# Expert (MoE) stage: sixteen group buffers laid over the weight-loading slots, and a longer software pipeline across the tensor, scalar and vector engines

A Trainium2 kernel in raw Bass, reviewed for correctness before it was run.

## The reference

~~~python
import numpy as np
import jax
import jax.numpy as jnp
def _softmax(x, axis=-1):
    return jax.nn.softmax(x, axis=axis)
def _gelu(x):
    return jax.nn.gelu(x, approximate=True)
def _silu(x):
    return jax.nn.silu(x)
def _sigmoid(x):
    return jax.nn.sigmoid(x)
def _layernorm(x, axis=-1, eps=1e-05):
    m = jnp.mean(x, axis=axis, keepdims=True)
    v = jnp.var(x, axis=axis, keepdims=True)
    return (x - m) / jnp.sqrt(v + eps)
def _scatter_add(tgt, idx, src, axis=0):
    return tgt.at[idx].add(src)
def _segment_sum(src, seg, n):
    return jax.ops.segment_sum(src, seg, n)
kernel_name = 'mk_xattn_ffn_d1_seqx_r4_7cbf67'
def setup_inputs(seed: int=0):
    np.random.seed(seed)
    _w = jnp.asarray
    def _rec_inputs():
        import jax
        import jax.numpy as jnp
        _rk = jax.random.key(seed)
        x = -0.0002928 + 1 * jax.random.normal(jax.random.fold_in(_rk, 1), (32, 256, 256), jnp.float32)
        _lenS = 256 - jax.random.randint(jax.random.fold_in(_rk, 7), (32,), 0, max(1, 256 // 4) + 1, jnp.int32)
        _lenS2 = 256 - jax.random.randint(jax.random.fold_in(_rk, 8), (32,), 0, max(1, 256 // 4) + 1, jnp.int32)
        _ctx_1024P = jax.random.normal(jax.random.fold_in(_rk, 11), (32, 16, 256), jnp.float32)
        _ctx_1024c = jax.random.dirichlet(jax.random.fold_in(_rk, 511), 0.3 * jnp.ones((16,), jnp.float32), (32, 256))
        _ctx_1024t = jnp.einsum('bsk,bkd->bsd', _ctx_1024c, _ctx_1024P)
        _ctx_1024t = _ctx_1024t * jax.lax.rsqrt(jnp.mean(jnp.square(_ctx_1024t)) + 1e-12) * 0.953939
        ctx_1024 = -1.39393e-06 + 0.999914 * (_ctx_1024t + 0.3 * jax.random.normal(jax.random.fold_in(_rk, 611), (32, 256, 256), jnp.float32))
        return (x, ctx_1024)
    x, ctx_1024 = _rec_inputs()
    def _L0_xattn_setup():
        import jax, jax.numpy as jnp
        import numpy as np
        B, N, QD, CD, H, DH = (2, 512, 256, 256, 8, 64)
        INNER = H * DH
        SCALE = DH ** (-0.5)
        def _split_heads(t):
            b, n, _ = t.shape
            return t.reshape(b, n, H, DH).transpose(0, 2, 1, 3)
        key = jax.random.key(seed)
        ks = jax.random.split(key, 11)
        s = lambda fan: 1.0 / np.sqrt(fan)
        return {'x': jax.random.normal(ks[0], (B, N, QD), jnp.float32), 'context': jax.random.normal(ks[1], (B, N, CD), jnp.float32), 'Wq1': jax.random.normal(ks[2], (QD, INNER), jnp.float32) * s(QD), 'Wk1': jax.random.normal(ks[3], (QD, INNER), jnp.float32) * s(QD), 'Wv1': jax.random.normal(ks[4], (QD, INNER), jnp.float32) * s(QD), 'Wq2': jax.random.normal(ks[5], (CD, INNER), jnp.float32) * s(CD), 'Wk2': jax.random.normal(ks[6], (CD, INNER), jnp.float32) * s(CD), 'Wv2': jax.random.normal(ks[7], (CD, INNER), jnp.float32) * s(CD), 'alpha_attn': jnp.zeros((), jnp.float32), 'Wout': jax.random.normal(ks[8], (INNER, QD), jnp.float32) * s(INNER), 'bout': jnp.zeros((QD,), jnp.float32)}
    _L0_xattn_all = _L0_xattn_setup()
    _L0_xattn_in = {k: v for k, v in _L0_xattn_all.items() if k in ('Wq1', 'Wk1', 'Wv1', 'Wq2', 'Wk2', 'Wv2', 'alpha_attn', 'Wout', 'bout')}
    del _L0_xattn_all
    def _L0_ffn_setup():
        import jax, jax.numpy as jnp
        import numpy as np
        N_EXPERTS = 16
        TOP_K = 4
        HIDDEN = 256
        INTER = 128
        B, S = (2, 256)
        key = jax.random.key(seed)
        k1, k2, k3, k4, k5 = jax.random.split(key, 5)
        return {'hidden_states': jax.random.normal(k1, (B, S, HIDDEN), dtype=jnp.float32), 'gate_w': jax.random.normal(k2, (N_EXPERTS, HIDDEN), dtype=jnp.float32) * 0.02, 'w1': jax.random.normal(k3, (N_EXPERTS, HIDDEN, INTER), dtype=jnp.float32) * 0.02, 'w3': jax.random.normal(k4, (N_EXPERTS, HIDDEN, INTER), dtype=jnp.float32) * 0.02, 'w2': jax.random.normal(k5, (N_EXPERTS, INTER, HIDDEN), dtype=jnp.float32) * 0.02}
    _L0_ffn_all = _L0_ffn_setup()
    _L0_ffn_in = {k: v for k, v in _L0_ffn_all.items() if k in ('gate_w', 'w1', 'w3', 'w2')}
    del _L0_ffn_all
    return {'x': x, 'ctx_1024': ctx_1024, 'L0_xattn_Wq1': _L0_xattn_in['Wq1'], 'L0_xattn_Wk1': _L0_xattn_in['Wk1'], 'L0_xattn_Wv1': _L0_xattn_in['Wv1'], 'L0_xattn_Wq2': _L0_xattn_in['Wq2'], 'L0_xattn_Wk2': _L0_xattn_in['Wk2'], 'L0_xattn_Wv2': _L0_xattn_in['Wv2'], 'L0_xattn_alpha_attn': _L0_xattn_in['alpha_attn'], 'L0_xattn_Wout': _L0_xattn_in['Wout'], 'L0_xattn_bout': _L0_xattn_in['bout'], 'L0_ffn_gate_w': _L0_ffn_in['gate_w'], 'L0_ffn_w1': _L0_ffn_in['w1'], 'L0_ffn_w3': _L0_ffn_in['w3'], 'L0_ffn_w2': _L0_ffn_in['w2']}
def reference(x, ctx_1024, L0_xattn_Wq1, L0_xattn_Wk1, L0_xattn_Wv1, L0_xattn_Wq2, L0_xattn_Wk2, L0_xattn_Wv2, L0_xattn_alpha_attn, L0_xattn_Wout, L0_xattn_bout, L0_ffn_gate_w, L0_ffn_w1, L0_ffn_w3, L0_ffn_w2):
    import jax
    import jax.numpy as jnp
    def _L0_xattn_ref(x, context, Wq1, Wk1, Wv1, Wq2, Wk2, Wv2, alpha_attn, Wout, bout):
        import jax, jax.numpy as jnp
        import numpy as np
        B, N, QD, CD, H, DH = (2, 512, 256, 256, 8, 64)
        INNER = H * DH
        SCALE = DH ** (-0.5)
        def _split_heads(t):
            b, n, _ = t.shape
            return t.reshape(b, n, H, DH).transpose(0, 2, 1, 3)
        q1 = _split_heads(x @ Wq1)
        k1 = _split_heads(x @ Wk1)
        v1 = _split_heads(x @ Wv1)
        q2 = _split_heads(context @ Wq2)
        k2 = _split_heads(context @ Wk2)
        v2 = _split_heads(context @ Wv2)
        sim1 = jnp.einsum('bhid,bhjd->bhij', q2, k1) * SCALE
        attn1 = jax.nn.softmax(sim1, axis=-1)
        out1 = jnp.einsum('bhij,bhjd->bhid', attn1, v1)
        sim2 = jnp.einsum('bhid,bhjd->bhij', q1, k2) * SCALE
        attn2 = jax.nn.softmax(sim2, axis=-1)
        out2 = jnp.einsum('bhij,bhjd->bhid', attn2, v2)
        alpha = jax.nn.sigmoid(alpha_attn)
        out = out1 * alpha + out2 * (1.0 - alpha)
        out = out.transpose(0, 2, 1, 3).reshape(out.shape[0], out.shape[2], INNER)
        return out @ Wout + bout
    def _L0_ffn_ref(hidden_states, gate_w, w1, w3, w2):
        import jax, jax.numpy as jnp
        import numpy as np
        N_EXPERTS = 16
        TOP_K = 4
        HIDDEN = 256
        INTER = 128
        B, S = (2, 256)
        b, s, h = hidden_states.shape
        x = hidden_states.reshape(-1, h)
        logits = jnp.einsum('th,eh->te', x, gate_w)
        probs = jax.nn.softmax(logits, axis=-1)
        topk_w, topk_idx = jax.lax.top_k(probs, TOP_K)
        topk_w = topk_w / jnp.sum(topk_w, axis=-1, keepdims=True)
        one_hot = (topk_idx[..., None] == jnp.arange(N_EXPERTS)).astype(topk_w.dtype)
        scores = jnp.einsum('tk,tke->te', topk_w, one_hot)
        g = jnp.einsum('th,ehi->tei', x, w1)
        u = jnp.einsum('th,ehi->tei', x, w3)
        act = jax.nn.silu(g) * u
        expert_out = jnp.einsum('tei,eih->teh', act, w2)
        out = jnp.einsum('teh,te->th', expert_out, scores)
        return out.reshape(b, s, h)
    x = x + _L0_xattn_ref(_layernorm(x, axis=-1), ctx_1024, L0_xattn_Wq1, L0_xattn_Wk1, L0_xattn_Wv1, L0_xattn_Wq2, L0_xattn_Wk2, L0_xattn_Wv2, L0_xattn_alpha_attn, L0_xattn_Wout, L0_xattn_bout)
    x = x + _L0_ffn_ref(_layernorm(x, axis=-1), L0_ffn_gate_w, L0_ffn_w1, L0_ffn_w3, L0_ffn_w2)
    return x
_drawn_inputs = setup_inputs
def setup_inputs(seed=0):
    import zlib
    import numpy as np
    out = dict(_drawn_inputs(seed))
    spreads = {'L0_xattn_bout': (0.0, 0.1)}
    factors = {'L0_ffn_gate_w': 8.0, 'L0_ffn_w1': 8.0, 'L0_ffn_w3': 8.0, 'L0_ffn_w2': 8.0}
    for name, (base, spread) in spreads.items():
        noise = np.random.default_rng([zlib.crc32(name.encode()), seed]).standard_normal(out[name].shape)
        drawn = base * np.exp(spread * noise) if base else spread * noise
        out[name] = jnp.asarray(drawn.astype(out[name].dtype))
    for name, factor in factors.items():
        out[name] = (out[name] * factor).astype(out[name].dtype)
    return out
~~~

## The kernel before

This version passed the check below.

Parts that the change does not touch are left out, as marked.

~~~python
import math
from contextlib import ExitStack
import concourse.bass as bass
from concourse import mybir
F32 = mybir.dt.float32
F32R = mybir.dt.float32r
U32 = mybir.dt.uint32
I32 = mybir.dt.int32
BF16 = mybir.dt.bfloat16
ALU = mybir.AluOpType
ACT = mybir.ActivationFunctionType
AX = mybir.AxisListType
P = 128
TOP_K = 4
EPS = 1e-5
HEAD_DIM = 64
def wait_alone(eng, sem, count):
    eng.wait_ge(sem, count)
    eng.nop(nofuse=True)
def flat(ap):
    names = " ".join("abcd"[:len(ap.shape) - 1])
    return ap.rearrange(f"p {names} -> p ({names})")
def spread(ap, axis, shape):
    return ap.unsqueeze(axis).to_broadcast(shape)
def wait(eng, sem, count):
    if isinstance(count, int) and count <= 0:
        return
    eng.wait_ge(sem, count)
def xattn_moe_kernel(nc, x, ctx, Wq1, Wk1, Wv1, Wq2, Wk2, Wv2, alpha_attn, Wout, bout,
                     gate_w, w1, w3, w2, out):
    B, S, D = x.shape
    INNER = Wq1.shape[1]
    E, _, I = w1.shape
    KT = D // P
    ST = S // P
    PAIRS = INNER // P
    STEPS = 2 * PAIRS
    PROJS = 6 * INNER * KT // 512
    LOWS = PROJS * 2 // 3
    SCALE = HEAD_DIM ** -0.5
    TOKENS = B * S
    TT = TOKENS // P
    GROUP = 2 * P
    REGION = TOKENS + GROUP
    ROW = D + 4
    GROUPS = TOKENS * TOP_K // GROUP + E
    MOST = TOKENS // GROUP
    DUMP = TOKENS * TOP_K
    PIECE = KT * INNER
    LOADS = 8
    TC = -(-GROUPS // P)
    assert S == 2 * P and D == 2 * P and INNER == 4 * P and I == P and B >= 4 and B % 4 == 0
    assert math.frexp(SCALE)[0] == 0.5
    assert GROUPS % LOADS == 0 and GROUPS >= 3 * LOADS
    ROUTER_STEPS = 20
    x_rows = nc.dram_tensor("x_rows", [E * REGION + E * GROUP, ROW], F32, kind="Internal").ap()
    y_rows = nc.dram_tensor("y_rows", [DUMP + 2 * E * GROUP, D], F32, kind="Internal").ap()
    mid_rows = nc.dram_tensor("mid_rows", [TOKENS, D], F32, kind="Internal").ap()
    group_table = nc.dram_tensor("group_table", [2, TC * P], I32, kind="Internal").ap()
    with ExitStack() as stack:
        def sb(name, shape, dt=F32, stack=stack):
            return stack.enter_context(nc.sbuf_tensor(name, shape, dt))
        def ps(name, shape, dt=F32, stack=stack):
            return stack.enter_context(nc.psum_tensor(name, shape, dt))
        def sem(name):
            return stack.enter_context(nc.semaphore(name))
        PROJ = [Wq2, Wk2, Wv2, Wk1, Wq1, Wv1]
        wgu_hi = sb("wgu_hi", [P, E, KT, 2, I], F32R)
        wdn_hi = sb("wdn_hi", [P, E, D], F32R)
        wgate = sb("wgate", [P, KT, 2, E], F32R)
        wout = sb("wout", [P, PAIRS, D])
        bias = sb("bias", [P, D])
# ... lines 73 to 112 left out
            lexp = small("lexp", [P, ST, E])
            lsum = small("lsum", [P, ST, E])
            pexp = small("pexp", [P, ST, E])
            top = small("top", [P, ST, 8])
            topi = small("topi", [P, ST, 8], U32)
            topf = small("topf", [P, ST, TOP_K])
            tsum = small("tsum", [P, ST])
            trec = small("trec", [P, ST])
            onehot = small("onehot", [P, ST, TOP_K, E])
            chosen = small("chosen", [P, ST, E])
            chosen_b = small("chosen_b", [P, ST, E], BF16)
            place = small("place", [P, ST, E])
            slotf = small("slotf", [P, ST, TOP_K])
            slot_i = small("slot_i", [P, ST, TOP_K], I32)
        with ExitStack() as later:
            late_slots = [sb(f"late_slot{i}", [P, PIECE], stack=later)[:, :] for i in range(E // 2 + E // 4)]
            wgu_lo = sb("wgu_lo", [P, E, KT, 2, I], F32R, later)
            wdn_lo = sb("wdn_lo", [P, E, D], F32R, later)
            wgu = [wgu_hi, wgu_lo]
            wdn = [wdn_hi, wdn_lo]
            xg = [sb(f"xg{i}", [P, 2, ROW], stack=later) for i in range(LOADS)]
            xgT = [[sb(f"xgT_hi{i}", [P, 2, KT, P], F32R, later), sb(f"xgT_lo{i}", [P, 2, KT, P], F32R, later)]
                   for i in range(2)]
            gated = [sb(f"gated{i}", [P, 2, I], stack=later) for i in range(2)]
            actT = [[sb(f"actT_hi{i}", [P, 2, P], F32R, later), sb(f"actT_lo{i}", [P, 2, P], F32R, later)]
                    for i in range(2)]
            y_out = [sb(f"y_out{i}", [P, 2, D], stack=later) for i in range(4)]
            plan = lambda name, shape, dt=F32: sb(name, shape, dt, later)
            count = plan("count", [P, E])
            over = plan("over", [P, E, MOST])
            ngroups = plan("ngroups", [P, E])
            trin = plan("trin", [P, E, E])
            ends = plan("ends", [P, E])
            past = plan("past", [P, TC, E])
            pastn = plan("pastn", [P, TC, E])
            texp = plan("texp", [P, TC])
            tstart = plan("tstart", [P, TC])
            trow = plan("trow", [P, TC])
            table = plan("table", [P, 2, TC], I32)
            base_i = plan("base_i", [P, E], I32)
        with ExitStack() as last:
            y_in = [sb(f"y_in{i}", [P, ST, TOP_K, D], stack=last) for i in range(4)]
            z = [sb(f"z{i}", [P, ST, D], stack=last) for i in range(4)]
        with ExitStack() as a:
            p_s = ps("p_s", [P, 4, 2 * S], stack=a)
            p_pt = ps("p_pt", [P, 2, 2 * S], stack=a)
            p_av = ps("p_av", [P, 2 * S], stack=a)
            p_x = ps("p_x", [P, 2 * S], stack=a)
        p_xt = ps("p_xt", [P, 2, 2, KT, P])
        p_gu = ps("p_gu", [P, 2, 2, 2 * I])
# ... lines 163 to 169 left out
        LATE_SLOTS = len(late_slots)
# ... lines 171 to 212 left out
        EARLY = len(PROJ)
        QUERIES = (0, 4)
        LOAD_ORDER = (0, 1, 4, 3, 5, 2)
# ... lines 216 to 228 left out
        MIDDLE = len(middle)
# ... lines 230 to 236 left out
        LATE = len(late)
# ... lines 238 to 243 left out
        N_CONST = 3
        EARLY_BEFORE = {0: (0, 1, 2), 3: (3,), 2: (4,), 8: (5,)}
        MIDDLE_BEFORE = {0: {9: 0, 10: 1, 1: 2, 4: 3}, 1: {3: 8, 8: 9, 9: 10, 1: 11}}
        MIDDLE_STEPS = {3: 4, 4: 5, 5: 6, 6: 7}
        assert EARLY == 6 and MIDDLE == 12 and STEPS == 8
        ORDER = (0, 3, 2, 8, 6, 9, 10, 11, 1, 7, 4, 5)
        LOW_ORDER = tuple(n for n in ORDER if n not in (4, 5, 10, 11))
# ... lines 251 to 261 left out
        def stage_a(eng, body):
# ... lines 263 to 269 left out
            body(B + 1, False, False, False, True)
        def stage_b(eng, body, before=0, after=3):
            for j in range(-before, LOADS):
                body(j, j % LOADS)
# ... lines 274 to 276 left out
            for j in range(GROUPS - LOADS, GROUPS + after):
                body(j, j % LOADS)
        def exists(j):
            return not isinstance(j, int) or 0 <= j < GROUPS
        def pad(eng, row, n, groups):
            to = x_rows[bass.ds(row, groups * GROUP), :].rearrange("(n p) d -> p n d", p=P)
            eng.dma_start(to[:, :, 0:D], spread(bias[:, :], 1, [P, 2 * groups, D])).then_inc(pads_sent, 16)
            eng.dma_start(to[:, :, D:D + 1].bitcast(I32), flat(pad_target[:, n:n + groups, :]).unsqueeze(2),
                          allow_slow_non_contiguous=True).then_inc(pads_sent, 16)
        def pad_experts(eng, experts):
            for e in experts:
                row = eng.value_load(base_i[0:1, e:e + 1], min_val=e * REGION, max_val=e * REGION + TOKENS)
                pad(eng, row, e, 1)
        @block.sync
        def _(sp):
# ... lines 292 to 295 left out
            def load_piece(pieces, n, arrivals):
                for dst, src in pieces[n][1]:
                    sp.dma_start(dst, src).then_inc(arrivals[n % len(arrivals)], 16)
            for n in range(EARLY):
                if n == 4:
# ... lines 301 to 328 left out
            sp.wait_ge(outp_done, B)
            for n in range(LATE):
                load_piece(late, n, late_in)
            iteration(B, False, True)
            sp.wait_ge(plan_step, 15)
            sp.dma_start(group_table.rearrange("v (c p) -> p v c", p=P), table[:, :, :],
                         allow_slow_non_contiguous=True).then_inc(table_out, 16)
            pad_experts(sp, range(0, E, 2))
            sp.wait_ge(table_out, 16)
            sp.dma_start(table_row[:, :, :], group_table.rearrange("(a v) n -> a v n", a=1)).then_inc(table_in, 16)
            sp.wait_ge(rows_sent, 16 * ST * TOP_K * B)
            sp.wait_ge(pads_sent, 32 * (E + 1))
            sp.wait_ge(table_in, 16)
            def load_group(j, r):
                row = sp.value_load(table_row[0:1, 0, bass.ds(j, 1)], min_val=0, max_val=E * REGION + (E - 1) * GROUP)
                sp.dma_start(xg[r][:, :, 0:D + 1],
                             x_rows[bass.ds(row, GROUP), 0:D + 1].rearrange("(n p) d -> p n d", p=P)).then_inc(xg_in[r], 16)
            for r in range(LOADS):
                load_group(r, r)
            with sp.Fori(1, GROUPS // LOADS) as q:
                for r in range(LOADS):
                    wait_alone(sp, xg_t, LOADS * (q - 1) + r + 1)
                    sp.wait_ge(y_sent[r % 4], 32 * (2 * q + r // 4 - 1))
                    load_group(LOADS * q + r, r)
            for i in range(4):
                sp.wait_ge(y_sent[i], 32 * (GROUPS // 4))
            sp.wait_ge(mid_stored, 16 * B)
            for r in range(4):
                sp.dma_start(y_in[r][:, :, :, :], y_dram[r]).then_inc(y_back[r], 16)
                sp.dma_start(z[r][:, :, :], mid_dram[r]).then_inc(y_back[r], 16)
            if B > 4:
                with sp.Fori(1, B // 4) as q:
                    for r in range(4):
                        sp.wait_ge(out_stored[r], 16 * q)
                        sp.dma_start(y_in[r][:, :, :, :], y_dram[4 * q + r]).then_inc(y_back[r], 16)
                        sp.dma_start(z[r][:, :, :], mid_dram[4 * q + r]).then_inc(y_back[r], 16)
        @block.gpsimd
        def _(pool):
            for t in (ident, before, ones, routed):
                v = t[tuple([slice(None)] * len(t.shape))]
                pool.memset(v, 1.0 if t is ones or t is before else 0.0).then_inc(consts_set, 1)
            pool.wait_ge(consts_set, 4)
            pool.affine_select(out=ident[:, :], in_=ident[:, :], compare_op=ALU.not_equal, fill=1.0,
                               base=0, pattern=[[-1, P]], channel_multiplier=1).then_inc(consts_set, 1)
            pool.affine_select(out=before[:, :], in_=before[:, :], compare_op=ALU.is_gt, fill=0.0,
# ... lines 374 to 401 left out
            def iteration(b, nxt, cur, prev, old):
# ... lines 403 to 415 left out
                if cur:
                    wait(pool, mid_set, b)
                    pool.wait_ge(x_landed, 16 * (b + 1))
                    pool.tensor_tensor(x_res[:, :, :], x_in[:, :, :], spread(bias[:, :], 1, [P, ST, D]),
# ... lines 420 to 423 left out
            def return_group(j, r):
                if exists(j):
                    wait_alone(pool, y_set, j + 1)
                    for i in range(2):
                        pool.indirect_dma_start(
                            y_rows, bass.IndirectOffsetOnAxis(ap=xg[r][:, i, D:D + 1].bitcast(I32), axis=0),
                            y_out[r % 4][:, i, :], None).then_inc(y_sent[r % 4], 16)
            stage_b(pool, return_group, after=0)
        @block.scalar
        def _(act):
            act.wait_ge(const_in, 16 * N_CONST)
            act.activation(al[:, 1:2], al[:, 0:1], ACT.Tanh, scale=0.5).then_inc(al_set, 1)
            act.wait_ge(gate_t, 1)
            act.copy(wgate[:, :, 0, :], p_x[:, 0:KT * E].rearrange("p (k e) -> p k e", k=KT)).then_inc(gate_hi, 1)
            act.wait_ge(al_set, 3)
            def early_piece(n):
# ... lines 440 to 442 left out
            def middle_piece(n):
                act.wait_ge(middle_in[n % 2], arrived(middle, 2, n))
                act.copy(middle[n][2], middle[n][0]).then_inc(middle_hi, 1)
            def value_evac(b, n, d):
                await_bank(b, n)
                act.activation(val[d][:, n % 2, :], proj_bank(n), ACT.Copy,
                               scale=alphas[:, d:d + 1]).then_inc(proj_out, 1)
            def proj_evac(b, n, dst):
                await_bank(b, n)
                act.copy(dst, proj_bank(n)).then_inc(proj_out, 1)
            def await_bank(b, n):
                if isinstance(b, int) and b == 0:
# ... lines 455 to 459 left out
            def probsT_out(b, u):
                act.wait_ge(pt_done, 2 * (STEPS * b + u) + 1)
                wait(act, av_done, STEPS * b + u)
                act.copy(flat(probsT[:, 0, :, :]), p_pt[:, 0, :]).then_inc(pt_out_a, 1)
            def attn_evac(b, p):
                act.wait_ge(av_done, STEPS * b + 2 * p + 2)
                act.copy(attnT[:, p, :], p_av[:, 0:S]).then_inc(attn_out, 1)
            def exps(b, u):
                act.wait_ge(nmx_set, STEPS * b + u + 1)
                wait(act, pt_done, 2 * (STEPS * b + u - 1))
                wait(act, inv_set, STEPS * b + u - 1)
                for g in range(4):
                    h, t = g // 2, g % 2
# ... lines 473 to 475 left out
            def iteration(b, nxt, cur, prev, old):
# ... lines 477 to 482 left out
                if cur:
                    act.wait_ge(x_t, b + 1)
                    act.copy(flat(rowsT[1][0][:, :, :]), p_av[:, :]).then_inc(rowsT_hi, 1)
                    proj_evac(b, 3, flat(kT[1][0][:, 2:4, :]))
                    proj_evac(b, 2, flat(kT[1][0][:, 0:2, :]))
# ... lines 488 to 502 left out
                if prev:
                    act.wait_ge(moe_t, pb + 1)
                    wait(act, logits_done, pb)
                    act.copy(flat(moeT[0][:, :, :]), p_pt[:, 1, :]).then_inc(moeT_hi, 1)
                if cur:
                    value_evac(b, 4, 1)
# ... lines 509 to 532 left out
                if prev:
                    act.wait_ge(logits_read, pb + 1)
                    wait(act, router_step, ROUTER_STEPS * pb)
                    act.activation(pexp[:, :, :], lexp[:, :, :], ACT.Exp).then_inc(router_exp, 1)
                if cur:
                    probsT_out(b, 5)
                    exps(b, 7)
            def middle_step(b, u):
                if isinstance(b, int) and b == 0:
                    middle_piece(MIDDLE_STEPS[u])
            def context_hi(b):
                act.wait_ge(ctx_t, b + 1)
                act.copy(flat(rowsT[0][0][:, :, :]), p_x[:, :]).then_inc(rowsT_hi, 1)
            def copies(m, t):
                act.wait_ge(ln2_set, m + 1)
                ins = act.copy(routed[:, t, 1:TOP_K, 0:D], spread(routed[:, t, 0, 0:D], 1, [P, TOP_K - 1, D]))
                if t == ST - 1:
                    ins.then_inc(copies_set, 1)
            stage_a(act, iteration)
            act.wait_ge(plan_step, 15)
            pad_experts(act, range(1, E, 2))
            def group(j, r):
                if exists(j - 1):
                    i = (r + 1) % 2
                    act.wait_ge(gu_done, j)
                    wait(act, act_t, j - 2)
                    act.activation(gated[i][:, :, :], p_gu[:, i, :, 0:I], ACT.Tanh, scale=0.5).then_inc(tanh_done, 1)
                if exists(j - 2):
                    i = r % 2
                    act.wait_ge(act_t, j - 1)
                    wait(act, down_done, j - 3)
                    act.copy(flat(actT[i][0][:, :, :]), p_at[:, i, 0:2 * P]).then_inc(actT_hi, 1)
                if exists(j - 3):
                    i, o = (r + 1) % 2, (r + 1) % 4
                    act.wait_ge(down_done, j - 2)
                    wait(act, y_sent[o], 8 * (j - 3 - o))
                    act.copy(flat(y_out[o][:, :, :]), flat(p_y[:, i, :, :])).then_inc(y_set, 1)
                if exists(j + 1):
                    i = (r + 1) % 2
                    act.wait_ge(xg_t, j + 2)
                    wait(act, gu_done, j)
                    act.copy(flat(xgT[i][0][:, :, :, :]), flat(p_xt[:, i, :, :, :])).then_inc(xgT_hi, 1)
            stage_b(act, group, before=1, after=3)
            for r in range(4):
                act.wait_ge(z_step, ST * TOP_K * (r + 1))
                act.dma_start(out_dram[r], z[r][:, :, :]).then_inc(out_stored[r], 16)
            if B > 4:
                with act.Fori(1, B // 4) as q:
                    for r in range(4):
                        act.wait_ge(z_step, ST * TOP_K * (4 * q + r + 1))
                        act.dma_start(out_dram[4 * q + r], z[r][:, :, :]).then_inc(out_stored[r], 16)
            for r in range(4):
                act.wait_ge(out_stored[r], 16 * (B // 4))
        @block.vector
        def _(dve):
            dve.wait_ge(al_set, 1)
            dve.tensor_scalar(alphas[:, 0:1], al[:, 1:2], 0.5, 0.5, ALU.mult, ALU.add).then_inc(al_set, 1)
            dve.tensor_scalar(alphas[:, 1:2], al[:, 1:2], -0.5, 0.5, ALU.mult, ALU.add).then_inc(al_set, 1)
            dve.wait_ge(gate_hi, 1)
            dve.tensor_tensor(wgate[:, :, 1, :], p_x[:, 0:KT * E].rearrange("p (k e) -> p k e", k=KT),
                              wgate[:, :, 0, :].bitcast(F32), ALU.subtract).then_inc(gate_lo, 1)
            dve.wait_ge(consts_set, 15)
            def probsT_out(b, u):
                dve.wait_ge(pt_done, 2 * (STEPS * b + u) + 2)
                wait(dve, av_done, STEPS * b + u)
                dve.tensor_copy(flat(probsT[:, 1, :, :]), p_pt[:, 1, :]).then_inc(pt_out_b, 1)
            def norm_stats(n, src):
# ... lines 600 to 614 left out
            def read_logits(m):
# ... lines 616 to 622 left out
                dve.tensor_tensor(lexp[:, :, :], lsum[:, :, :], spread(lmax[:, :], 2, [P, ST, E]),
                                  ALU.subtract).then_inc(logits_read, 1)
            def router_top(m):
                step = ROUTER_STEPS * m
# ... lines 627 to 633 left out
            def router_onehot(m):
                step = ROUTER_STEPS * m
                TE = [P, ST, TOP_K, E]
# ... lines 637 to 652 left out
            def route(m):
                step = ROUTER_STEPS * m
                TE = [P, ST, TOP_K, E]
# ... lines 656 to 670 left out
            def row_max(b, u):
                dve.wait_ge(scores_done, STEPS * b + nth_scores(u))
                i = u % 2
                wait(dve, exp_done, 4 * (STEPS * b + u - 1))
                dve.tensor_reduce(nmx[i][:, :], p_s[:, 2 * i:2 * i + 2, :].rearrange("p h (t k) -> p (h t) k", t=ST),
                                  AX.X, ALU.max, negate=True).then_inc(nmx_set, 1)
            def normalise(b, u):
                i = u % 2
                dve.wait_ge(exp_done, 4 * (STEPS * b + u + 1))
                wait(dve, normed_p, 4 * (STEPS * b + u - 1))
                dve.reciprocal(inv[i][:, :], sums[i][:, :]).then_inc(inv_set, 1)
            def context_lo(b):
                dve.wait_ge(rowsT_hi, 2 * b + 1)
                dve.tensor_tensor(flat(rowsT[0][1][:, :, :]), p_x[:, :],
                                  flat(rowsT[0][0][:, :, :]).bitcast(F32), ALU.subtract).then_inc(rowsT_lo, 1)
            def proj_rest(b, n, dst):
                if isinstance(b, int) and b == 0:
                    for m in EARLY_BEFORE.get(n, ()):
                        dve.wait_ge(early_hi, m + 1)
                        slot, _, hi, lo, factor = early[m]
                        dve.scalar_tensor_tensor(lo, slot, factor, hi.bitcast(F32),
                                                 ALU.mult, ALU.subtract).then_inc(early_lo, 1)
                dve.wait_ge(proj_out, PROJS * b + nth(n))
                dve.tensor_tensor(flat(dst[1]), proj_bank(n), flat(dst[0]).bitcast(F32), ALU.subtract).then_inc(proj_lo, 1)
            def half(parts, i):
                return [t[:, 2 * i:2 * i + 2, :] for t in parts]
            def iteration(b, nxt, cur, prev, old):
# ... lines 698 to 711 left out
                if cur:
                    dve.wait_ge(rowsT_hi, 2 * b + 2)
                    dve.tensor_tensor(flat(rowsT[1][1][:, :, :]), p_av[:, :],
                                      flat(rowsT[1][0][:, :, :]).bitcast(F32), ALU.subtract).then_inc(rowsT_lo, 1)
                if old:
                    route(b - 2)
# ... lines 718 to 728 left out
                if prev:
                    dve.wait_ge(outp_done, pb + 1)
                    dve.wait_ge(x_res_set, pb + 1)
                    wait(dve, mid_stored, 16 * pb)
                    dve.tensor_tensor(flat(x_mid[:, :, :]), p_x[:, :], flat(x_res[:, :, :]),
                                      ALU.add).then_inc(mid_set, 1)
# ... lines 735 to 741 left out
                if prev:
                    wait(dve, rows_sent, 16 * ST * TOP_K * pb)
                    norm_apply(norm2(b, cur), x_mid, lambda t: routed[:, t, 0, 0:D], ln2_set)
                if cur:
                    proj_rest(b, 1, half(qT[0], 1))
                    proj_rest(b, 7, half(kT[0], 1))
                if prev:
                    dve.wait_ge(moeT_hi, pb + 1)
                    dve.tensor_tensor(flat(moeT[1][:, :, :]), p_pt[:, 1, :],
                                      flat(moeT[0][:, :, :]).bitcast(F32), ALU.subtract).then_inc(moeT_lo, 1)
                if nxt:
                    dve.wait_ge(x_landed, 16 * (b + 2))
# ... lines 754 to 777 left out
            TE = [P, TC, E]
# ... lines 779 to 786 left out
            planned(dve.tensor_tensor(past[:, :, :], spread(group_no[:, :], 2, TE), spread(ends[:, :], 1, TE), ALU.is_ge))
            planned(dve.tensor_reduce(texp[:, :], past[:, :, :], AX.X, ALU.add))
            planned(dve.tensor_tensor(pastn[:, :, :], past[:, :, :], spread(ngroups[:, :], 1, TE), ALU.mult))
            planned(dve.tensor_reduce(tstart[:, :], pastn[:, :, :], AX.X, ALU.add))
            planned(dve.tensor_tensor(tstart[:, :], group_no[:, :], tstart[:, :], ALU.subtract))
            planned(dve.tensor_scalar(trow[:, :], texp[:, :], float(REGION), None, ALU.mult))
            planned(dve.tensor_copy(base_i[:, :], base[:, :]))
            planned(dve.scalar_tensor_tensor(trow[:, :], tstart[:, :], float(GROUP), trow[:, :], ALU.mult, ALU.add))
            dve.tensor_scalar(table[:, 1, :], texp[:, :], float(E - 1), None, ALU.min)
            planned(dve.tensor_copy(table[:, 0, :], trow[:, :]))
            for n in range(LATE):
                dve.wait_ge(late_in[n], arrived(late, LATE_SLOTS, n))
                slot, _, hi, lo = late[n]
                dve.tensor_tensor(lo, slot, hi.bitcast(F32), ALU.subtract).then_inc(late_lo, 1)
            def group(j, r):
                if exists(j - 1):
                    i = (r + 1) % 2
                    dve.wait_ge(tanh_done, j)
                    dve.scalar_tensor_tensor(gated[i][:, :, :], gated[i][:, :, :], 1.0, p_gu[:, i, :, 0:I],
                                             ALU.add, ALU.mult).then_inc(gate_step, 1)
                    dve.wait_ge(gate_step, j)
                    dve.tensor_tensor(gated[i][:, :, :], p_gu[:, i, :, I:2 * I], gated[i][:, :, :],
                                      ALU.mult).then_inc(act_set, 1)
                if exists(j - 2):
                    i = r % 2
                    dve.wait_ge(actT_hi, j - 1)
                    wait(dve, down_done, j - 3)
                    dve.tensor_tensor(flat(actT[i][1][:, :, :]), p_at[:, i, 0:2 * P],
                                      flat(actT[i][0][:, :, :]).bitcast(F32), ALU.subtract).then_inc(actT_lo, 1)
                if exists(j + 1):
                    i = (r + 1) % 2
                    dve.wait_ge(xgT_hi, j + 2)
                    wait(dve, gu_done, j)
                    dve.tensor_tensor(flat(xgT[i][1][:, :, :, :]), flat(p_xt[:, i, :, :, :]),
                                      flat(xgT[i][0][:, :, :, :]).bitcast(F32), ALU.subtract).then_inc(xgT_lo, 1)
            stage_b(dve, group, before=1, after=2)
            def total(b, r, loads):
                dve.wait_ge(y_back[r], loads)
                for k in range(TOP_K):
                    for t in range(ST):
                        if k:
                            dve.wait_ge(z_step, ST * TOP_K * b + ST * k + t - 1)
                        dve.scalar_tensor_tensor(z[r][:, t, :], y_in[r][:, t, k, :],
                                                 share[:, bass.ds(ST * b + t, 1), k], z[r][:, t, :],
                                                 ALU.mult, ALU.add).then_inc(z_step, 1)
            for r in range(4):
                total(r, r, 32)
            if B > 4:
                with dve.Fori(1, B // 4) as q:
                    for r in range(4):
                        total(4 * q + r, r, 32 * (q + 1))
        @block.tensor
        def _(pe):
# ... lines 840 to 844 left out
            PASSES = ((0, 0), (0, 1), (1, 0))
# ... lines 846 to 851 left out
            def project_cols(n, w, pair0):
                for j in range(2):
                    c = (pair0 + j) * P
                    i = 0
                    for k in range(KT):
                        for a, r in PASSES:
                            mm = pe.matmul(proj_bank(n)[:, j * S:(j + 1) * S], wp[a][:, w, k, c:c + P],
                                           rowsT[w // 3][r][:, k, :], start=(i == 0), stop=(i == 5))
                            i += 1
                mm.then_inc(proj_done, 1)
            def project_rows(n, w, t):
                i = 0
                for k in range(KT):
                    for r, a in PASSES:
                        mm = pe.matmul(proj_bank(n), rowsT[w // 3][r][:, k, t * P:(t + 1) * P], wp[a][:, w, k, :],
                                       start=(i == 0), stop=(i == 5))
                        i += 1
                mm.then_inc(proj_done, 1)
            def project(b, n):
                if n == 0:
# ... lines 872 to 874 left out
                if n == 0:
                    wait(pe, exp_done, 4 * (STEPS * b - 1))
                elif n == 3:
                    wait(pe, exp_done, 4 * STEPS * b)
                elif n == 6:
                    if not isinstance(b, int) or b >= 2:
                        pe.wait_ge(router_step, ROUTER_STEPS * (b - 2) + 15)
                elif n == 9:
                    wait(pe, pt_out_a, STEPS * b)
                elif n == 10:
                    wait(pe, attn_out, PAIRS * b)
                elif n == 11:
                    wait(pe, pt_out_b, STEPS * b)
                elif n == 1:
                    pe.wait_ge(exp_done, 4 * (STEPS * b + 2))
# ... lines 890 to 898 left out
            def scores(b, u):
# ... lines 900 to 910 left out
                for t in range(ST):
                    for i, (q, k) in enumerate(PASSES):
                        for h in range(2):
                            r = HEAD_DIM * h
                            mm = pe.matmul(p_s[:, 2 * d + h, t * S:(t + 1) * S],
                                           qT[d][q][r:r + HEAD_DIM, p, t * P:(t + 1) * P],
                                           kT[d][k][r:r + HEAD_DIM, p, :], start=(i == 0), stop=(i == 2))
                mm.then_inc(scores_done, 1)
            def probs_t(b, u, prev=False):
                if u == 0:
# ... lines 921 to 927 left out
                for h in range(2):
                    pe.wait_ge(normed_p, 4 * (STEPS * b + u) + 2 * h + 2)
                    for k in range(ST):
                        for t in range(ST):
                            mm = pe.transpose(p_pt[:, h, k * S + t * P:k * S + (t + 1) * P],
                                              probs[u % 2][:, h, t, k * P:(k + 1) * P], ident[:, :])
                    mm.then_inc(pt_done, 1)
            def attend(b, u, cur=True):
                p, d = u // 2, u % 2
# ... lines 937 to 942 left out
                for k in range(ST):
                    for h in range(2):
                        r = HEAD_DIM * h
                        c = p * P + r
                        mm = pe.matmul(p_av[r:r + HEAD_DIM, 0:S], val[d][:, k, c:c + HEAD_DIM], probsT[:, h, k, :],
                                       start=(d == 0 and k == 0), stop=(d == 1 and k == ST - 1),
                                       skip_group_check=True)
                mm.then_inc(av_done, 1)
            def context_t(b):
                pe.wait_ge(ctx_landed, 16 * (b + 1))
# ... lines 953 to 959 left out
            def rows_t(b):
                pe.wait_ge(ln1_set, b + 1)
                wait(pe, attn_out, PAIRS * b - 1)
                transpose_rows(p_av, lambda t: rows[:, t, :]).then_inc(x_t, 1)
            def moe_rows_t(m, cur):
# ... lines 965 to 967 left out
            def out_project(b, cur):
# ... lines 969 to 973 left out
                for t in range(ST):
                    for c in range(PAIRS):
                        if t == 0 and c == PAIRS - 1:
                            pe.wait_ge(attn_out, PAIRS * (b + 1))
                        mm = pe.matmul(p_x[:, t * D:(t + 1) * D], attnT[:, c, t * P:(t + 1) * P], wout[:, c, :],
                                       start=(c == 0), stop=(c == PAIRS - 1))
                mm.then_inc(outp_done, 1)
            def logits(m, nxt):
                pe.wait_ge(moeT_lo, m + 1)
                if nxt:
                    pe.wait_ge(rowsT_lo, 2 * m + 5)
                for t in range(ST):
                    c = 2 * E * t
                    for k in range(KT):
                        pe.matmul(p_x[:, c:c + 2 * E], moeT[0][:, k, t * P:(t + 1) * P],
                                  flat(wgate[:, k, :, :]), start=(k == 0), stop=False, skip_group_check=True)
                        mm = pe.matmul(p_x[:, c:c + E], moeT[1][:, k, t * P:(t + 1) * P],
                                       wgate[:, k, 0, :], start=False, stop=(k == KT - 1), skip_group_check=True)
                mm.then_inc(logits_done, 1)
            def places(m):
                pe.wait_ge(router_step, ROUTER_STEPS * m + 13)
# ... lines 995 to 1054 left out
                    probs_t(b, 4)
                if prev:
                    logits(pb, nxt)
                if cur:
                    scores(b, 7)
                    attend(b, 4)
                    probs_t(b, 5)
            stage_a(pe, iteration)
            pe.wait_ge(table_in, 16)
            pe.wait_ge(middle_hi, MIDDLE)
            pe.wait_ge(late_lo, LATE)
            def expert_of(j):
                return pe.value_load(table_row[0:1, 1, bass.ds(j, 1)], min_val=0, max_val=E - 1)
            experts = {}
            def group(j, r):
                if exists(j - 2) and r < 2:
                    experts[(r - 2) % LOADS] = expert_of(j - 2)
                if exists(j + 1):
                    i = (r + 1) % 2
                    pe.wait_ge(xg_in[(r + 1) % LOADS], xg_loads(j + 1, r + 1))
                    wait(pe, xgT_lo, j)
                    for n in range(2):
                        for k in range(KT):
                            mm = pe.transpose(p_xt[:, i, n, k, :], xg[(r + 1) % LOADS][:, n, k * P:(k + 1) * P], ident[:, :])
                    mm.then_inc(xg_t, 1)
                if exists(j):
                    i = r % 2
                    experts[r] = expert_of(j)
                    pe.wait_ge(xgT_lo, j + 1)
                    wait(pe, act_set, j - 1)
                    for n in range(2):
                        m = 0
                        for k in range(KT):
                            for h, a in PASSES:
                                mm = pe.matmul(p_gu[:, i, n, :], xgT[i][h][:, n, k, :],
                                               wgu[a][:, bass.ds(experts[r], 1), k, :, :].rearrange("p e g i -> p (e g i)"),
                                               start=(m == 0), stop=(m == 5))
                                m += 1
                    mm.then_inc(gu_done, 1)
                if exists(j - 1):
                    i = (r + 1) % 2
                    pe.wait_ge(act_set, j)
                    wait(pe, actT_lo, j - 2)
                    for n in range(2):
                        mm = pe.transpose(p_at[:, i, n * P:(n + 1) * P], gated[i][:, n, :], ident[:, :])
                    mm.then_inc(act_t, 1)
                if exists(j - 2):
                    i = r % 2
                    pe.wait_ge(actT_lo, j - 1)
                    wait(pe, y_set, j - 3)
                    for n in range(2):
                        for m, (h, a) in enumerate(PASSES):
                            mm = pe.matmul(p_y[:, i, n, :], actT[i][h][:, n, :],
                                           wdn[a][:, bass.ds(experts[(r - 2) % LOADS], 1), :].rearrange("p e d -> p (e d)"),
                                           start=(m == 0), stop=(m == 2))
                    mm.then_inc(down_done, 1)
            def xg_loads(j, r):
                return 16 // LOADS * (j - r % LOADS) + 16
            stage_b(pe, group, before=1, after=2)
_INS = ['x', 'ctx_1024', 'L0_xattn_Wq1', 'L0_xattn_Wk1', 'L0_xattn_Wv1', 'L0_xattn_Wq2', 'L0_xattn_Wk2',
        'L0_xattn_Wv2', 'L0_xattn_alpha_attn', 'L0_xattn_Wout', 'L0_xattn_bout', 'L0_ffn_gate_w', 'L0_ffn_w1',
        'L0_ffn_w3', 'L0_ffn_w2']
def kernel(**inputs):
    import numpy as _np
    import concourse.bacc as _bacc
    from concourse import mybir as _mybir
    from concourse.bass_utils import run_bass_kernel_spmd as _run
    nc = _bacc.Bacc("TRN2", target_bir_lowering=False, num_devices=1)
    arrays, args = {}, []
    for name in _INS:
        a = _np.ascontiguousarray(inputs[name])
        arrays[f"in_{name}_dram"] = a
        args.append(nc.dram_tensor(f"in_{name}_dram", a.shape, _mybir.dt.from_np(a.dtype), kind="ExternalInput").ap())
    shape = _np.shape(inputs["x"])
    args.append(nc.dram_tensor("out_0_dram", shape, _mybir.dt.float32, kind="ExternalOutput").ap())
# ... lines 1130 to 1133 left out
~~~

## The change

The change deepens the pipeline of the expert stage. Sixteen gathered groups may be in flight instead of eight, and the extra buffers fit because `xg_more`, `xgT`, `gated`, `actT` and `y_out` reuse the space of `late_slots` once the low weight parts have been computed. The tensor engine transposes group j+2, projects group j, transposes the activations of group j-2 and does the down projection of group j-4 in one trip. The evacuations into `xgT`, `gated` and `actT` by the scalar and vector engines therefore have more time, and the operands of the next group come first in their trips.

~~~diff
--- before.py
+++ after.py
@@ -46,9 +46,9 @@
     GROUPS = TOKENS * TOP_K // GROUP + E
     MOST = TOKENS // GROUP
     DUMP = TOKENS * TOP_K
     PIECE = KT * INNER
-    LOADS = 8
+    LOADS = 16
     TC = -(-GROUPS // P)
     assert S == 2 * P and D == 2 * P and INNER == 4 * P and I == P and B >= 4 and B % 4 == 0
     assert math.frexp(SCALE)[0] == 0.5
     assert GROUPS % LOADS == 0 and GROUPS >= 3 * LOADS
@@ -124,20 +124,24 @@
             place = small("place", [P, ST, E])
             slotf = small("slotf", [P, ST, TOP_K])
             slot_i = small("slot_i", [P, ST, TOP_K], I32)
         with ExitStack() as later:
-            late_slots = [sb(f"late_slot{i}", [P, PIECE], stack=later)[:, :] for i in range(E // 2 + E // 4)]
-            wgu_lo = sb("wgu_lo", [P, E, KT, 2, I], F32R, later)
-            wdn_lo = sb("wdn_lo", [P, E, D], F32R, later)
-            wgu = [wgu_hi, wgu_lo]
-            wdn = [wdn_hi, wdn_lo]
-            xg = [sb(f"xg{i}", [P, 2, ROW], stack=later) for i in range(LOADS)]
+            with ExitStack() as loading:
+                late_slots = [sb(f"late_slot{i}", [P, PIECE], stack=loading)[:, :] for i in range(E // 2 + E // 4)]
+            xg_more = [sb(f"xg{i}", [P, 2, ROW], stack=later) for i in range(LOADS // 2, LOADS)]
             xgT = [[sb(f"xgT_hi{i}", [P, 2, KT, P], F32R, later), sb(f"xgT_lo{i}", [P, 2, KT, P], F32R, later)]
                    for i in range(2)]
             gated = [sb(f"gated{i}", [P, 2, I], stack=later) for i in range(2)]
             actT = [[sb(f"actT_hi{i}", [P, 2, P], F32R, later), sb(f"actT_lo{i}", [P, 2, P], F32R, later)]
                     for i in range(2)]
             y_out = [sb(f"y_out{i}", [P, 2, D], stack=later) for i in range(4)]
+            spare = sb("spare", [P, PIECE * len(late_slots) - LOADS * ROW - 2 * (4 * KT * P + 2 * I + 4 * P) - 8 * D],
+                       stack=later)
+            wgu_lo = sb("wgu_lo", [P, E, KT, 2, I], F32R, later)
+            wdn_lo = sb("wdn_lo", [P, E, D], F32R, later)
+            wgu = [wgu_hi, wgu_lo]
+            wdn = [wdn_hi, wdn_lo]
+            xg = [sb(f"xg{i}", [P, 2, ROW], stack=later) for i in range(LOADS // 2)] + xg_more
             plan = lambda name, shape, dt=F32: sb(name, shape, dt, later)
             count = plan("count", [P, E])
             over = plan("over", [P, E, MOST])
             ngroups = plan("ngroups", [P, E])
@@ -343,13 +347,15 @@
                 row = sp.value_load(table_row[0:1, 0, bass.ds(j, 1)], min_val=0, max_val=E * REGION + (E - 1) * GROUP)
                 sp.dma_start(xg[r][:, :, 0:D + 1],
                              x_rows[bass.ds(row, GROUP), 0:D + 1].rearrange("(n p) d -> p n d", p=P)).then_inc(xg_in[r], 16)
             for r in range(LOADS):
+                if r == LOADS // 2:
+                    sp.wait_ge(late_lo, LATE)
                 load_group(r, r)
             with sp.Fori(1, GROUPS // LOADS) as q:
                 for r in range(LOADS):
                     wait_alone(sp, xg_t, LOADS * (q - 1) + r + 1)
-                    sp.wait_ge(y_sent[r % 4], 32 * (2 * q + r // 4 - 1))
+                    sp.wait_ge(y_sent[r % 4], 32 * (LOADS // 4 * (q - 1) + r // 4 + 1))
                     load_group(LOADS * q + r, r)
             for i in range(4):
                 sp.wait_ge(y_sent[i], 32 * (GROUPS // 4))
             sp.wait_ge(mid_stored, 16 * B)
@@ -551,29 +557,29 @@
             stage_a(act, iteration)
             act.wait_ge(plan_step, 15)
             pad_experts(act, range(1, E, 2))
             def group(j, r):
+                if exists(j + 1):
+                    i = (r + 1) % 2
+                    act.wait_ge(xg_t, j + 2)
+                    wait(act, gu_done, j)
+                    act.copy(flat(xgT[i][0][:, :, :, :]), flat(p_xt[:, i, :, :, :])).then_inc(xgT_hi, 1)
                 if exists(j - 1):
                     i = (r + 1) % 2
                     act.wait_ge(gu_done, j)
                     wait(act, act_t, j - 2)
                     act.activation(gated[i][:, :, :], p_gu[:, i, :, 0:I], ACT.Tanh, scale=0.5).then_inc(tanh_done, 1)
-                if exists(j - 2):
-                    i = r % 2
-                    act.wait_ge(act_t, j - 1)
-                    wait(act, down_done, j - 3)
+                if exists(j - 3):
+                    i = (r + 1) % 2
+                    act.wait_ge(act_t, j - 2)
+                    wait(act, down_done, j - 4)
                     act.copy(flat(actT[i][0][:, :, :]), p_at[:, i, 0:2 * P]).then_inc(actT_hi, 1)
-                if exists(j - 3):
-                    i, o = (r + 1) % 2, (r + 1) % 4
-                    act.wait_ge(down_done, j - 2)
-                    wait(act, y_sent[o], 8 * (j - 3 - o))
+                if exists(j - 5):
+                    i, o = (r + 1) % 2, (r - 5) % 4
+                    act.wait_ge(down_done, j - 4)
+                    wait(act, y_sent[o], 8 * (j - 5 - o))
                     act.copy(flat(y_out[o][:, :, :]), flat(p_y[:, i, :, :])).then_inc(y_set, 1)
-                if exists(j + 1):
-                    i = (r + 1) % 2
-                    act.wait_ge(xg_t, j + 2)
-                    wait(act, gu_done, j)
-                    act.copy(flat(xgT[i][0][:, :, :, :]), flat(p_xt[:, i, :, :, :])).then_inc(xgT_hi, 1)
-            stage_b(act, group, before=1, after=3)
+            stage_b(act, group, before=1, after=5)
             for r in range(4):
                 act.wait_ge(z_step, ST * TOP_K * (r + 1))
                 act.dma_start(out_dram[r], z[r][:, :, :]).then_inc(out_stored[r], 16)
             if B > 4:
@@ -798,29 +804,25 @@
                 dve.wait_ge(late_in[n], arrived(late, LATE_SLOTS, n))
                 slot, _, hi, lo = late[n]
                 dve.tensor_tensor(lo, slot, hi.bitcast(F32), ALU.subtract).then_inc(late_lo, 1)
             def group(j, r):
+                i = (r + 1) % 2
+                if exists(j + 1):
+                    dve.wait_ge(xgT_hi, j + 2)
+                    dve.tensor_tensor(flat(xgT[i][1][:, :, :, :]), flat(p_xt[:, i, :, :, :]),
+                                      flat(xgT[i][0][:, :, :, :]).bitcast(F32), ALU.subtract).then_inc(xgT_lo, 1)
                 if exists(j - 1):
-                    i = (r + 1) % 2
                     dve.wait_ge(tanh_done, j)
                     dve.scalar_tensor_tensor(gated[i][:, :, :], gated[i][:, :, :], 1.0, p_gu[:, i, :, 0:I],
                                              ALU.add, ALU.mult).then_inc(gate_step, 1)
                     dve.wait_ge(gate_step, j)
                     dve.tensor_tensor(gated[i][:, :, :], p_gu[:, i, :, I:2 * I], gated[i][:, :, :],
                                       ALU.mult).then_inc(act_set, 1)
-                if exists(j - 2):
-                    i = r % 2
-                    dve.wait_ge(actT_hi, j - 1)
-                    wait(dve, down_done, j - 3)
+                if exists(j - 3):
+                    dve.wait_ge(actT_hi, j - 2)
                     dve.tensor_tensor(flat(actT[i][1][:, :, :]), p_at[:, i, 0:2 * P],
                                       flat(actT[i][0][:, :, :]).bitcast(F32), ALU.subtract).then_inc(actT_lo, 1)
-                if exists(j + 1):
-                    i = (r + 1) % 2
-                    dve.wait_ge(xgT_hi, j + 2)
-                    wait(dve, gu_done, j)
-                    dve.tensor_tensor(flat(xgT[i][1][:, :, :, :]), flat(p_xt[:, i, :, :, :]),
-                                      flat(xgT[i][0][:, :, :, :]).bitcast(F32), ALU.subtract).then_inc(xgT_lo, 1)
-            stage_b(dve, group, before=1, after=2)
+            stage_b(dve, group, before=1, after=3)
             def total(b, r, loads):
                 dve.wait_ge(y_back[r], loads)
                 for k in range(TOP_K):
                     for t in range(ST):
@@ -1066,20 +1068,19 @@
             def expert_of(j):
                 return pe.value_load(table_row[0:1, 1, bass.ds(j, 1)], min_val=0, max_val=E - 1)
             experts = {}
             def group(j, r):
-                if exists(j - 2) and r < 2:
-                    experts[(r - 2) % LOADS] = expert_of(j - 2)
-                if exists(j + 1):
-                    i = (r + 1) % 2
-                    pe.wait_ge(xg_in[(r + 1) % LOADS], xg_loads(j + 1, r + 1))
-                    wait(pe, xgT_lo, j)
+                i = r % 2
+                if exists(j - 4) and r < 4:
+                    experts[(r - 4) % LOADS] = expert_of(j - 4)
+                if exists(j + 2):
+                    pe.wait_ge(xg_in[(r + 2) % LOADS], xg_loads(j + 2, r + 2))
+                    wait(pe, xgT_lo, j + 1)
                     for n in range(2):
                         for k in range(KT):
-                            mm = pe.transpose(p_xt[:, i, n, k, :], xg[(r + 1) % LOADS][:, n, k * P:(k + 1) * P], ident[:, :])
+                            mm = pe.transpose(p_xt[:, i, n, k, :], xg[(r + 2) % LOADS][:, n, k * P:(k + 1) * P], ident[:, :])
                     mm.then_inc(xg_t, 1)
                 if exists(j):
-                    i = r % 2
                     experts[r] = expert_of(j)
                     pe.wait_ge(xgT_lo, j + 1)
                     wait(pe, act_set, j - 1)
                     for n in range(2):
@@ -1090,28 +1091,26 @@
                                                wgu[a][:, bass.ds(experts[r], 1), k, :, :].rearrange("p e g i -> p (e g i)"),
                                                start=(m == 0), stop=(m == 5))
                                 m += 1
                     mm.then_inc(gu_done, 1)
-                if exists(j - 1):
-                    i = (r + 1) % 2
-                    pe.wait_ge(act_set, j)
-                    wait(pe, actT_lo, j - 2)
+                if exists(j - 2):
+                    pe.wait_ge(act_set, j - 1)
+                    wait(pe, actT_lo, j - 4)
                     for n in range(2):
                         mm = pe.transpose(p_at[:, i, n * P:(n + 1) * P], gated[i][:, n, :], ident[:, :])
                     mm.then_inc(act_t, 1)
-                if exists(j - 2):
-                    i = r % 2
-                    pe.wait_ge(actT_lo, j - 1)
-                    wait(pe, y_set, j - 3)
+                if exists(j - 4):
+                    pe.wait_ge(actT_lo, j - 3)
+                    wait(pe, y_set, j - 5)
                     for n in range(2):
                         for m, (h, a) in enumerate(PASSES):
                             mm = pe.matmul(p_y[:, i, n, :], actT[i][h][:, n, :],
-                                           wdn[a][:, bass.ds(experts[(r - 2) % LOADS], 1), :].rearrange("p e d -> p (e d)"),
+                                           wdn[a][:, bass.ds(experts[(r - 4) % LOADS], 1), :].rearrange("p e d -> p (e d)"),
                                            start=(m == 0), stop=(m == 2))
                     mm.then_inc(down_done, 1)
             def xg_loads(j, r):
                 return 16 // LOADS * (j - r % LOADS) + 16
-            stage_b(pe, group, before=1, after=2)
+            stage_b(pe, group, before=2, after=4)
 _INS = ['x', 'ctx_1024', 'L0_xattn_Wq1', 'L0_xattn_Wk1', 'L0_xattn_Wv1', 'L0_xattn_Wq2', 'L0_xattn_Wk2',
         'L0_xattn_Wv2', 'L0_xattn_alpha_attn', 'L0_xattn_Wout', 'L0_xattn_bout', 'L0_ffn_gate_w', 'L0_ffn_w1',
         'L0_ffn_w3', 'L0_ffn_w2']
 def kernel(**inputs):
~~~

## The check

The check is the build for the chip, then a run in the instruction-level simulator with its race detector on. The run must end, and the outputs must be finite and agree with the reference within bounds. The ways it can end:

A. it passes
B. a data race: two accesses to the same memory (SBUF, PSUM or DRAM) that nothing orders, a PSUM bank conflict among them
C. a semaphore race: a wait that different increments can meet, or an increment or clear that is not ordered with a wait and can change what the wait sees
D. deadlock or hang: instructions wait on each other for ever, whether the build finds the cycle, the simulator stops, or the run times out
E. NaN or inf turns up in an output or on the way
F. wrong values: finite, but they differ from the reference by more than the check allows
G. a read of memory that was never written or still holds another tile's data, or an access out of bounds
H. the build refuses the kernel: no space, an operand or instruction that the hardware rules do not allow, or a check of the builder such as low-precision accumulation
I. the chip stops the program with an error

## The review, before the run

Numbers: GROUPS = 8192*4/256 + 16 = 144, LOADS = 16, nine blocks of sixteen. The assert on GROUPS holds.

**`p_at` (least trust).** Slot i is written by the tensor engine's transposes and read by the scalar copy into `actT[i][0]`, then by the vector subtraction that raises `actT_lo`.
- In trip j the tensor engine writes group j-2 into `p_at[:, j%2]`. The previous tenant of that slot is group j-4.
- Its last reader is the subtraction that brings `actT_lo` to j-3. The new line is `wait(pe, actT_lo, j - 4)`, which covers only groups up to j-5.
- The old code moved group j-1 and waited for j-2. The same rule moved by one trip gives j-3.

Does another wait close the gap?
- `pe.wait_ge(act_set, j - 1)` proves that the vector engine finished the activation of group j-2, in its trip j-1. The subtraction for group j-4 is in that trip but after it: `if exists(j - 3)` follows `if exists(j - 1)`.
- `xgT_lo >= j+1` comes from the first step of that same trip.
- The scalar engine's trip j-1 likewise does the tanh of group j-2 before it copies group j-4 out of `p_at`, so that read is not covered either.
- The wait that would cover both, `pe.wait_ge(actT_lo, j - 3)`, stands in the `exists(j - 4)` block, after the transposes.

First case: j = 4. Group 2 goes into `p_at[:, 0]`, where group 0 lies. The wait count is 0, so `wait` emits nothing.

In the steady state, the twelve gate/up matmuls between the `act_set` wait and the transposes usually hide this in time. That is not an order. At j = 144 there is no gate/up work, so the transposes of group 142 start as soon as `act_set` reaches 143. The vector engine then turns to reading group 140 from the same bank. The Trainium skill's "PSUM — Partial Sum Buffer" page says that such an overlap of two engines in one bank and quadrant is an error and is not arbitrated.

**Other PSUM.**
- `p_xt`: group j+2 follows group j, and `xgT_lo >= j+1` covers it. Safe.
- `p_gu`: `act_set >= j-1` covers group j-2. Safe.
- `p_y`: group j-4 follows j-6, and `y_set >= j-5` covers it. Safe.

**SBUF operands.**
- `xgT`: the scalar engine waits for `gu_done >= j`, and the vector engine inherits that through `xgT_hi`. Safe.
- `actT`: `down_done >= j-4` is inherited through `actT_hi`, so dropping the vector wait is sound.
- `gated`: `act_t >= j-2` covers group j-3. Safe.
- `y_out`: `8 * (j - 5 - o)` with `o = (r - 5) % 4` names the group four earlier. Safe.

**Shared space.**
- Twelve slots hold 12288 words. The new tenants take 4160+2048+512+1024+2048 = 9792 and `spare` 2496, so `wgu_lo` stays behind the slots.
- Loads 8 to 15 wait for `late_lo`. The tensor engine waits for it before any `xg_t`, which orders `xgT` and the later buffers.
- `y_in` and `z` now lie over these buffers, but every `y_sent` total comes first.
- The plan tensors move 5632 words lower, over attention-stage memory whose layout is not shown. This is a smaller doubt.

**Counts.**
- `xg_loads` gives 16q+16. Safe.
- The sync engine's `LOADS // 4 * (q - 1) + r // 4 + 1` matches group 16(q-1)+r. Safe.
- Tails of 4, 5 and 3 trips reach group 143 on the tensor, scalar and vector engines.
- `experts` is reloaded for r < 4, which matches the j-4 use.

**Deadlock.** Tracing trips -2 to 6 finds each wait met by an earlier trip or an earlier step. Sixteen loads exceed the pipeline depth.

**Build and numerics.** More expert registers are live, about five at once. The arithmetic is unchanged.

Chances: A 8%, B 84%, C 1%, D 2%, E 0.5%, F 1.5%, G 1%, H 1.5%, I 0.5%.

Forecast: B.

## The result

The version failed with a data race.

~~~text
PsumBankConflict: PSUM bank conflict (core 0): PE WRITE(p_at) and the earlier Activation READ(p_at) both use PSUM bank 4, partitions 0-31, and nothing orders them: the earlier instruction is Activation instruction #2029 and engine PE is only synchronized with Activation instructions through #2028. Two engines may not access one 2048-byte PSUM bank within the same 32-partition quadrant at the same time, reads included and whether or not their bytes overlap (here partitions 0-127 on Activation and 0-127 on PE): the bank is one single-ported RAM per partition and the hardware does not arbitrate. On trn2 the NEFF runs to completion and NRT reports TRAINIUM_NC_ERROR_TYPE_PSUM_COLLISION (NRT_EXEC_COMPLETED_WITH_ERR, code 1004), a colliding read can return corrupted data and a colliding Activation or DVE write is mostly dropped; measured for every pairing of a PE write, an Activation read or write and a DVE read or write in one block, clean across quadrants and across banks. Order the two with a semaphore wait, or put them on different banks. (neuron-cc's scheduler fences such pairs, in a pass concourse does not run; Tile serializes the accesses to each PSUM bank.)
Prior Instruction I-2646 : ACT TensorCopy wait:S[act_t]>=1 out=[dt.float32r@actT_hi0_set:[[256, 128], [1, 256]]] in=[dt.float32@p_at_set:[[1024, 128], [1, 256]]]  update:S[actT_hi_set]++1
Current Instruction I-7108 :  PE Matmult wait:S[act_set]>=3 out=[dt.float32@p_at_set:[[1024, 128], [1, 128]]] in=[dt.float32@ident_set:[[128, 128], [1, 128]], dt.float32@gated0_set:[[256, 128], [1, 128]]] start_tensor_calc=True stop_tensor_calc=True is_transpose=True tile_size=(128, 128) tile_position=(0, 0) 
~~~

## The repair

A later version passed the same check. Against the failing version:

~~~diff
--- before.py
+++ after.py
@@ -1088,19 +1088,19 @@
                         for k in range(KT):
                             for h, a in PASSES:
                                 mm = pe.matmul(p_gu[:, i, n, :], xgT[i][h][:, n, k, :],
                                                wgu[a][:, bass.ds(experts[r], 1), k, :, :].rearrange("p e g i -> p (e g i)"),
                                                start=(m == 0), stop=(m == 5))
                                 m += 1
                     mm.then_inc(gu_done, 1)
                 if exists(j - 2):
                     pe.wait_ge(act_set, j - 1)
-                    wait(pe, actT_lo, j - 4)
+                    wait(pe, actT_lo, j - 3)
                     for n in range(2):
                         mm = pe.transpose(p_at[:, i, n * P:(n + 1) * P], gated[i][:, n, :], ident[:, :])
                     mm.then_inc(act_t, 1)
                 if exists(j - 4):
                     pe.wait_ge(actT_lo, j - 3)
                     wait(pe, y_set, j - 5)
                     for n in range(2):
                         for m, (h, a) in enumerate(PASSES):
                             mm = pe.matmul(p_y[:, i, n, :], actT[i][h][:, n, :],
~~~

## Why

**The fault.** Each of the two slots of `p_at` has one writer and two readers in the expert stage. The tensor engine's transposes write it. The scalar engine then copies it into `actT[i][0]`, and the vector engine subtracts from it and raises `actT_lo`. The slot is free once `actT_lo` has counted the group that used it.

In trip j the failing version transposes group j-2 into slot `r % 2`, whose previous tenant is group j-4. Groups count from 0, so group j-4 is done with the slot when `actT_lo` reaches j-3. The line before the transposes is `wait(pe, actT_lo, j - 4)`, which covers only groups up to j-5.

The earlier version moved group j-1 and waited for j-2, which is the count of group j-3, two groups back. The change moved this step by one trip and lowered the wait count by two.

**How the message comes about.**
- The refused tensor instruction waits `S[act_set]>=3` and reads `gated0`. Since the line is `pe.wait_ge(act_set, j - 1)`, this is j = 4, and the transpose is of group 2 into slot 0.
- The earlier scalar instruction waits `S[act_t]>=1` and writes `actT_hi0`. Its line is `act.wait_ge(act_t, j - 2)`, so this is the scalar trip j = 3, copying group 0 out of slot 0.
- At j = 4 the count in `wait(pe, actT_lo, j - 4)` is 0, and the helper `wait` returns without emitting anything.

What the tensor engine does know comes through `act_set >= 3`. That needs the vector engine's second multiply for group 2, which needs `tanh_done >= 3`, which is the scalar tanh of group 2 in scalar trip 3. In that trip the copy out of `p_at` comes directly after the tanh.

This fits the tool's "only synchronized with Activation instructions through #2028" while the read is #2029. The wait `xgT_lo >= 5` reaches only the first step of the same scalar trip. `pe.wait_ge(actT_lo, j - 3)`, which would have ordered the pair, stands in the `exists(j - 4)` block, after the transposes.

**The repair.** It is one line: `wait(pe, actT_lo, j - 3)`. At j = 4 it requires `actT_lo >= 1`, so the vector subtraction for group 0 has finished. That subtraction waited for `actT_hi`, so the scalar copy has finished too. The same arithmetic holds in every later trip. At j = 2 and 3 the count is not positive and nothing is emitted, which is right because each slot is then on its first group.

This is a cure and not a silencing: both readers of the old tenant are ordered before the overwrite. In a trip that does both steps it also makes the later `actT_lo` wait redundant; trips 146 and 147 have no transposes of activations, and there the later wait is still needed.

It adds no cycle. `actT_lo >= j-3` needs scalar and vector trip j-1, and these need tensor work only up to trip j-2. The later version passed the check.

No other line of the change takes part: the layout over `late_slots`, the sixteen loads, the reordered scalar and vector trips and the dropped vector wait all stay as they were in the version that passed.

**Not settled.** The tool stopped at the scalar read. The vector read of group 0 in the same slot is equally unordered by the code, but no run above reports it. The time cost of the tighter wait was not run.

## On a chip

It could do harm on a chip: the Trainium skill's "PSUM — Partial Sum Buffer" page says that overlapping accesses by two engines to one bank and quadrant are not arbitrated, end with status 1004 and mostly give the reader wrong data. By the code, a transpose that lands before the read would also replace group j-4's activations with those of group j-2. Whether the accesses really meet depends on timing: the twelve gate/up matmuls usually stand between, but not in the trips after the last group, and no chip run is shown.

## The review in hindsight

The review named the fault, the line, the first trip and the letter. The deciding step was to name the slot's previous tenant, "The previous tenant of that slot is group j-4", and set its release count j-3 against the wait that was written.

It then asked whether another wait closed the gap, and placed the `act_set` signal inside the vector and scalar trips. The reads of `p_at` come after that signal's source, so the signal proves nothing about them. It covered the scalar copy as well as the vector subtraction, and the scalar copy is the access the tool reported. It also refused to count the twelve gate/up matmuls as an order.

Its smaller doubt, the plan tensors moved 5632 words lower, came to nothing: the later version kept that layout and passed.

## What to carry to other kernels

When a pipeline step moves to another trip, recompute the reuse wait of every double-buffered slot from the slot's previous tenant: with two slots, groups counted from 0 and one increment per group, the write of group g needs the last reader's count for group g-2, which is g-1. A wait on another semaphore of the same engine helps only if its increment is on the read itself or on a later instruction in that engine's program order, so look at where in the trip the signal is raised. Check the first trip in which a slot is used again, because a count that falls to zero there may emit no wait at all.
